# A change to a kernel

A Trainium2 kernel in raw Bass. Each change is traced through the code before it is run; then its result is given, and at the end why.

## The inputs

From the reference program:

~~~python
kernel_name = 'mk_prb_d1_jaxref_r8_c50e51'
_drawn_inputs = setup_inputs
def setup_inputs(seed: int=0):
    np.random.seed(seed)
    _w = jnp.asarray
    def _L0_attn_setup():
        import jax, jax.numpy as jnp
        import numpy as np
        D_MODEL, N_HEADS, D_LATENT = (128, 16, 32)
        HEAD_DIM = D_MODEL // N_HEADS
        B, T = (2, 256)
        def apply_rope(x):
            Tn, D = (x.shape[1], x.shape[3])
            inv_freq = 1.0 / 10000.0 ** (jnp.arange(0, D, 2, dtype=jnp.float32) / D)
            t = jnp.arange(Tn, dtype=jnp.float32)
            freqs = jnp.outer(t, inv_freq)
            sin_f = jnp.sin(freqs)[None, :, None, :]
            cos_f = jnp.cos(freqs)[None, :, None, :]
            x1, x2 = jnp.split(x, 2, axis=-1)
            return jnp.concatenate([x1 * cos_f - x2 * sin_f, x1 * sin_f + x2 * cos_f], axis=-1)
        key = jax.random.key(seed)
        ks = jax.random.split(key, 5)
        s = lambda fan_in: 1.0 / np.sqrt(fan_in)
        return {'x': jax.random.normal(ks[0], (B, T, D_MODEL), jnp.float32), 'Wq': jax.random.normal(ks[1], (D_MODEL, D_MODEL), jnp.float32) * s(D_MODEL), 'bq': jnp.zeros((D_MODEL,), jnp.float32), 'Wkv_down': jax.random.normal(ks[2], (D_MODEL, D_LATENT), jnp.float32) * s(D_MODEL), 'bkv_down': jnp.zeros((D_LATENT,), jnp.float32), 'Wkv_up': jax.random.normal(ks[3], (D_LATENT, 2 * D_MODEL), jnp.float32) * s(D_LATENT), 'bkv_up': jnp.zeros((2 * D_MODEL,), jnp.float32), 'Wo': jax.random.normal(ks[4], (D_MODEL, D_MODEL), jnp.float32) * s(D_MODEL), 'bo': jnp.zeros((D_MODEL,), jnp.float32)}
    _L0_attn_in = _L0_attn_setup()
    def _L0_ffn_setup():
        import jax, jax.numpy as jnp
        import numpy as np
        H = 128
        E = 8
        B, S = (4, 256)
        key = jax.random.key(seed)
        k1, k2, k3, k4 = jax.random.split(key, 4)
        x = jax.random.normal(k1, (B, S, H), dtype=jnp.float32)
        wg = jax.random.normal(k2, (H, E), dtype=jnp.float32) * 0.02
        W = jax.random.normal(k3, (E, H, H), dtype=jnp.float32) * 0.02
        b = jax.random.normal(k4, (E, H), dtype=jnp.float32) * 0.02
        return {'x': x, 'wg': wg, 'W': W, 'b': b}
    _L0_ffn_in = _L0_ffn_setup()
    _d = {'L0_attn_x': _L0_attn_in['x'], 'L0_attn_Wq': _L0_attn_in['Wq'], 'L0_attn_bq': _L0_attn_in['bq'], 'L0_attn_Wkv_down': _L0_attn_in['Wkv_down'], 'L0_attn_bkv_down': _L0_attn_in['bkv_down'], 'L0_attn_Wkv_up': _L0_attn_in['Wkv_up'], 'L0_attn_bkv_up': _L0_attn_in['bkv_up'], 'L0_attn_Wo': _L0_attn_in['Wo'], 'L0_attn_bo': _L0_attn_in['bo'], 'L0_ffn_wg': _L0_ffn_in['wg'], 'L0_ffn_W': _L0_ffn_in['W'], 'L0_ffn_b': _L0_ffn_in['b']}
    _x0 = _d['L0_attn_x']
    _d['L0_attn_x'] = jax.random.normal(jax.random.fold_in(jax.random.key(seed), 1), (16, 256, 128), dtype=_x0.dtype)
    del _x0
    return _d
def setup_inputs(seed=0):
    import zlib
    import numpy as np
    out = dict(_drawn_inputs(seed))
    spreads = {'L0_attn_bq': (0.0, 0.503),
     'L0_attn_bkv_down': (0.0, 0.1),
     'L0_attn_bkv_up': (0.0, 0.1),
     'L0_attn_bo': (0.0, 0.1)}
    factors = {'L0_ffn_b': 8.0}
    for name, (base, spread) in spreads.items():
        noise = np.random.default_rng([zlib.crc32(name.encode()), seed]).standard_normal(out[name].shape)
        drawn = base * np.exp(spread * noise) if base else spread * noise
        out[name] = jnp.asarray(drawn.astype(out[name].dtype))
    for name, factor in factors.items():
        out[name] = (out[name] * factor).astype(out[name].dtype)
    return out
~~~

## The kernel

This version passes the check below. Parts that the changes do not touch are left out, as marked.

~~~python
import numpy as np
import concourse.bass as bass
from concourse import mybir
from contextlib import ExitStack
B, T, D = 16, 256, 128
NH, HD = 16, 8
LAT = 32
NE = 8
P = 128
KT = T // P
NT = B * KT
NTOK = B * T
# ... lines 13 to 15 left out
PAIRS = NH // 2
Q_STACK = ((0, 3), (1, 2), (2, 1))
K_STACK = 3, 2, 1
TERMS = 6
HROWS = TERMS * HD
SROWS = 2 * HROWS
HEADS = [0, 2, 4, 6, 1, 3, 5, 7, 8, 10, 12, 14, 9, 11, 13, 15]
DVE_HEADS = (3, 7, 9, 12, 15)
SLOTS = 18
SCORES = {0: 0, 1: 2, 2: 4, 3: 6, 5: 8, 6: 10, 7: 12, 8: 14}
# ... lines 26 to 31 stand in the diff
                       rope_cos, rope_sin, decay, ident, identb, before, onesb, head_mean, one_rows,
                       expert_rank, expert_base, spare_slot, out):
    f32, bf16, u32 = mybir.dt.float32, mybir.dt.bfloat16, mybir.dt.uint32
    ALU, ACT, AX = mybir.AluOpType, mybir.ActivationFunctionType, mybir.AxisListType
    ds = bass.ds
    ctx = ExitStack()
    with ctx:
# ... lines 39 to 42 left out
        parts_dram = nc.dram_tensor("parts_dram", (2, 3, 2, P, T), bf16, kind="Internal").ap()
# ... lines 44 to 46 left out
        wq_sb, wqr_sb = sb("wq_sb", [D, P]), sb("wqr_sb", [D, P])
        bq_sb, bqr_sb, bd_sb = sb("bq_sb", [P, 1]), sb("bqr_sb", [P, 1]), sb("bd_sb", [LAT, 1])
        wd_sb = sb("wd_sb", [D, LAT])
        wk_sb, wkr_sb, wv_sb = sb("wk_sb", [LAT + 1, P]), sb("wkr_sb", [LAT + 1, P]), sb("wv_sb", [LAT + 1, P])
        wo_sb, bo_sb = sb("wo_sb", [P, D]), sb("bo_sb", [P, D])
        wg_sb, wet_sb, be_sb = sb("wg_sb", [D, NE]), sb("wet_sb", [D, NE * D]), sb("be_sb", [P, NE * D])
        cos_sb, sin_sb = sb("cos_sb", [P, T]), sb("sin_sb", [P, T])
        decay_sb = sb("decay_sb", [P, KT * T])
# ... lines 55 to 60 left out
        xnT = sb("xnT", [D, NTOK])
# ... lines 62 to 69 left out
        pre = [sb(f"pre{i}", [P, NT, NE]) for i in range(6)]
# ... lines 71 to 75 left out
        cT = [sb(f"cT{i}", [LAT + 1, T]) for i in range(2)]
        turn1, turn2 = sb("turn1", [P, 2, T]), sb("turn2", [P, 2, T])
        qk = [sb(f"qk{i}", [P, 2, T]) for i in range(2)]
        part = [sb(f"part{i}", [P, 2, T], bf16) for i in range(3)]
# ... lines 80 to 82 left out
        csum = [sb(f"csum{i}", [LAT, 1]) for i in range(2)]
        cmean = [sb(f"cmean{i}", [LAT + 1, P]) for i in range(2)]
        ones_lat = sb("ones_lat", [LAT, P])
        Qs = [sb(f"Qs{i}", [P, PAIRS, T], bf16) for i in range(2)]
        Ks = [sb(f"Ks{i}", [P, 2, PAIRS, T], bf16) for i in range(2)]
# ... lines 88 to 91 left out
        probs = sb("probs", [P, NH, KT * T])
# ... lines 93 to 103 left out
        Mb = [bank(f"misc{i}") for i in range(3)]
# ... lines 105 to 122 left out
        rt = sem("rt")
# ... lines 124 to 127 left out
        routed = sem("routed")
        scattered = sem("scattered")
        c_done = sem("c_done")
        q_done = sem("q_done")
        mt_done = sem("mt_done")
        v_done = sem("v_done")
        k_done = sem("k_done")
# ... lines 135 to 140 left out
        c_evac = sem("c_evac")
        q_rope = sem("q_rope")
        mt_evac = sem("mt_evac")
        v_evac = sem("v_evac")
        k_rope = sem("k_rope")
# ... lines 146 to 151 left out
        cmean_done = sem("cmean_done")
# ... lines 153 to 156 left out
        y_done = sem("y_done")
        qk_done = sem("qk_done")
        rest_done = sem("rest_done")
        parts_out = sem("parts_out")
        raw_done = sem("raw_done")
        reduced = sem("reduced")
# ... lines 163 to 165 left out
        exp_done = sem("exp_done")
        mul_dve = sem("mul_dve")
        mul_pool = sem("mul_pool")
# ... lines 169 to 177 left out
        max_out = [sem(f"max_out{i}") for i in range(2)]
        stack_in = [sem(f"stack_in{i}") for i in range(2)]
        part_done = [sem(f"part_done{i}") for i in range(3)]
        block = ctx.enter_context(nc.Block())
        def count(n, most=None):
            if not isinstance(n, int):
                return n
            return max(0, n if most is None else min(n, most))
        def values_of(i, k):
            v = Va[i][:, k, :]
# ... lines 188 to 198 stand in the diff
            after_second()
            step(1, 1, None, 0)
            step(2, 0, "on", 1)
            step(3, 1, "on", 1)
            for first, last, ffn in ((2, NCH // 2, "on"), (1 + NCH // 2, B // 2 - 2, "over")):
                with eng.Fori(first, last + 1) as u:
                    step(2 * u, 0, ffn, u)
                    step(2 * u + 1, 1, ffn, u)
            for s in range(B - 2, B + 2):
                if s == B - 1:
                    after_loops()
                step(s, s % 2, "over", s // 2)
        @block.sync
        def _(sp):
            sp.wait_ge(init_dve, 1)
            sp.dma_start(slots_in[0:NTOK, :].rearrange("(a p) d -> p a d", p=P), ffn_all[:, :, :]).then_inc(zeroed, 16)
            xv = x.rearrange("b (k p) d -> p (b k) d", p=P)
            for i in range(2):
                sp.dma_start(x_all[:, i * CK:(i + 1) * CK, :], xv[:, i * CK:(i + 1) * CK, :]).then_inc(x_in[i], 16)
            with sp.Fori(2, NCH - 1, 2) as c:
                for i in range(2):
                    t = sp.snap(c * CK + i * CK)
                    sp.wait_ge(x_in[i], count(c * 8))
# ... lines 222 to 246 stand in the diff
                f = has(s)
                other = 1 - par
                c = s - 2
                at = {k: held(v) for k, v in (
                    ("s-1", s - 1), ("s-2", c), ("s+2", s + 2), ("2s", 2 * s), ("2s+1", 2 * s + 1), ("48s+96", 48 * s + 96), ("16s", 16 * s), ("16s+16", 16 * s + 16))}
                if ffn == "on":
                    first = held(c * (CK * P))
                    sp.wait_ge(scattered, 16 * NT)
                    sp.wait_ge(ft_done, count(at["s-2"]))
                    sp.dma_start(exin[:, :, :], slots_in[ds(first, CK * P), :].rearrange("(k p) d -> p k d", p=P)
# ... lines 257 to 266 stand in the diff
                    if f["attn"]:
                        sp.wait_ge(s_done, count(at["16s"]))
# ... lines 269 to 282 stand in the diff
                sp.wait_ge(res_done, count(b + 1))
                sp.dma_start(ov[:, ds(b * KT, KT), :], x_all[:, ds(b * KT, KT), :]).then_inc(out_done, 16)
            sp.wait_ge(out_done, 16 * B)
        @block.gpsimd
        def _(pool):
            for i in range(2):
                nc.gpsimd.memset(Qs[i][:, :, :].rearrange("p g t -> p (g t)").bitcast(u32), 0)
                nc.gpsimd.memset(Va[i][:, :, :], 0.0)
                last = nc.gpsimd.memset(Ks[i][:, :, :, :].rearrange("p e g t -> p (e g t)").bitcast(u32), 0)
# ... lines 292 to 295 left out
                nc.gpsimd.memset(v[:, :, 0, 8:9], 1.0)
                last = nc.gpsimd.memset(v[:, :, 1, 24:25], 1.0)
            last.then_inc(init_pool, 1)
            def step(s, par, ffn, u):
# ... lines 300 to 323 stand in the diff
                        nc.gpsimd.tensor_tensor(part[2][:, :, :], rest[:, :, :], part[1][:, :, :],
                                                op=ALU.subtract).then_inc(part_done[2], 1)
            def scatter():
                pool.wait_ge(routed, 1)
                pool.wait_ge(zeroed, 16)
                pool.wait_ge(xn_copied, NCH)
                for t in range(NT):
                    nc.gpsimd.indirect_dma_start(
                        out=slots_in[:, :], out_offset=bass.IndirectOffsetOnAxis(ap=dest_u[:, t:t + 1], axis=0),
                        in_=xn_all[:, t, :], in_offset=None).then_inc(scattered, 16)
            def gather():
                pool.wait_ge(ex_stored, 16 * NCH)
                for t in range(NT):
                    nc.gpsimd.indirect_dma_start(
                        out=ffn_all[:, t, :], out_offset=None, in_=slots_out[:, :],
                        in_offset=bass.IndirectOffsetOnAxis(ap=src_u[:, t:t + 1], axis=0)).then_inc(gathered, 16)
            pool.wait_ge(xn_done, NCH)
            pool.wait_ge(w_late, 16 * 23)
            nc.gpsimd.tensor_tensor(x_all[:, :, :], x_all[:, :, :], bo_sb[:, :].unsqueeze(1).broadcast_to([P, NT, D]),
                                    op=ALU.add).then_inc(biased, 1)
            run_steps(pool, step, nothing, scatter, gather)
            pool.wait_ge(gathered, 16 * NT)
        @block.scalar
        def _(act):
            for to, src in ((id_sb, ident), (wg_sb, wg)):
                act.dma_start(to[:, :], src).then_inc(w_early, 16)
            late = [(wq_sb, wq), (wqr_sb, wqr), (bq_sb, bq), (bqr_sb, bqr), (wd_sb, wd), (bd_sb, bd), (wk_sb, wk),
                    (wkr_sb, wkr), (wv_sb, wv), (cos_sb, rope_cos), (sin_sb, rope_sin), (idb_sb, identb),
                    (before_sb, before), (onesb_sb, onesb), (hmean_sb, head_mean),
                    (rank_sb, expert_rank), (base_sb, expert_base), (spare_sb, spare_slot), (decay_sb, decay),
                    (wo_sb, wo), (bo_sb, bo.broadcast_to([P, D])), (wet_sb, wet), (be_sb, be.broadcast_to([P, NE * D]))]
            for to, src in late:
                act.dma_start(to[:, :], src).then_inc(w_late, 16)
            act.wait_ge(init_pool, 1)
            for i in range(2):
                for e in range(2):
                    act.dma_start(Ks[i][SROWS:SROWS + 4, e, :, :].rearrange("p g t -> p (g t)"),
# ... lines 361 to 363 left out
            nc.scalar.activation(std[:, :], var[:, :], ACT.Sqrt, bias=eps_sb[:, 0:1]).then_inc(std_done, 1)
            def xT_out(c, i):
                act.wait_ge(xT_done, count(c + 1))
                nc.scalar.activation(xnT[:, ds(c * (CK * P), CK * P)], Sb[i][:, :], ACT.Identity)
                act.wait_ge(lg_done, count(c - 1))
                nc.scalar.activation(xnT_ring[:, i, :], Sb[i][:, :], ACT.Identity).then_inc(xT_evac, 1)
# ... lines 370 to 376 left out
            def step(s, par, ffn, u):
                f = has(s)
                other = 1 - par
                p, a, o = s + 1, s - 1, s - 2
                for t in range(SLOTS):
                    if f["attn"] and t in SCORES:
                        for i in (SCORES[t], SCORES[t] + 1):
                            h = HEADS[i]
                            act.wait_ge(s_done, count(16 * a + i + 1))
                            if i % 4 == 0:
# ... lines 387 to 403 stand in the diff
                        act.wait_ge(mk_done, count(p - 1))
                        nc.scalar.activation(part[0][:, 1, :], qk[other][:, 1, :], ACT.Identity,
                                             accum_out=ksum[other][:, 0:1]).then_inc(part_done[0], 1)
                    if ffn == "on" and t == 3:
                        act.wait_ge(ft_done, s - 1)
                        nc.scalar.activation(exT[:, :], Mb[1][:, :], ACT.Identity).then_inc(ft_evac, 1)
# ... lines 410 to 416 stand in the diff
                        act.wait_ge(mem_done, count(s + 1))
                        act.wait_ge(gth_done, count(s))
                        nc.scalar.activation(th[:, :], Mb[0][:, 0:2 * NH], ACT.Tanh, scale=0.5).then_inc(th_done, 1)
                    if f["fin"] and t == 8:
                        act.wait_ge(o2t_done, count(o + 1))
                        nc.scalar.activation(OT[:, :], Mb[2][:, 0:T], ACT.Identity).then_inc(o2t_evac, 1)
                    if f["mx"] and t == 10:
                        act.wait_ge(v_done, count(s + 1))
                        act.wait_ge(pv_done, count(4 * (s - 1)))
                        for k in range(KT):
                            last = nc.scalar.activation(values_of(par, k),
                                                        Mb[0][:, k * P:(k + 1) * P].rearrange("p (g e d) -> p g e d", e=2, d=HD),
                                                        ACT.Identity)
                        last.then_inc(v_evac, 1)
                    if f["mx"] and t == 11:
                        act.wait_ge(mt_done, count(2 * s + 1))
# ... lines 433 to 438 stand in the diff
                        nc.scalar.activation(Oacc[:, 0, :], PVb[:, 0:T], ACT.Identity).then_inc(o_evac, 1)
            def gate_exp():
                act.wait_ge(rt_shift, 1)
                nc.scalar.activation(expl[:, :, :], shifted[:, :, :], ACT.Exp).then_inc(rt_exp, 1)
            run_steps(act, step, gate_exp, nothing)
        @block.vector
        def _(dve):
            nc.vector.memset(ffn_all[:, :, :], 0.0).then_inc(init_dve, 1)
            for i in range(2):
                nc.vector.memset(cT[i][LAT:LAT + 1, :], 1.0)
                nc.vector.memset(cmean[i][LAT:LAT + 1, :], 1.0)
            nc.vector.memset(ones_lat[:, :], 1.0)
            nc.vector.memset(eps_sb[:, :], LN_EPS).then_inc(init_dve, 1)
            def tile_stats(t):
                nc.vector.bn_stats(stats[:, ds(t, 1), :].rearrange("p a n -> p (a n)"),
                                   x_all[:, ds(t, 1), :].rearrange("p a n -> p (a n)")).then_inc(stat, 1)
# ... lines 455 to 460 left out
            nc.vector.tensor_tensor(mean2[:, :], stats[:, :, 1], stats[:, :, 4], op=ALU.add)
            nc.vector.tensor_tensor(mgap[:, :], stats[:, :, 1], stats[:, :, 4], op=ALU.subtract)
            nc.vector.tensor_tensor(ssq[:, :], stats[:, :, 2], stats[:, :, 5], op=ALU.add).then_inc(joined, 1)
            dve.wait_ge(joined, 1)
            nc.vector.tensor_scalar(mean[:, :], mean2[:, :], 0.5, None, ALU.mult)
            nc.vector.tensor_scalar(mgap2[:, :], mgap[:, :], 0.5, None, ALU.mult).then_inc(joined, 1)
            dve.wait_ge(joined, 2)
            nc.vector.tensor_tensor(msq[:, :], mgap2[:, :], mgap2[:, :], op=ALU.mult).then_inc(joined, 1)
            dve.wait_ge(joined, 3)
            nc.vector.scalar_tensor_tensor(var[:, :], ssq[:, :], 1.0 / D, msq[:, :], op0=ALU.mult,
                                           op1=ALU.add).then_inc(var_done, 1)
# ... lines 472 to 474 left out
            def normalise(c, i):
                dve.wait_ge(xT_done, count(c - 1))
                dve.wait_ge(xn_copied, count(c - 1))
                for k in range(CK):
                    t = c * CK + k
                    last = nc.vector.tensor_scalar(
                        xn_ring[:, i, k, :], x_all[:, ds(t, 1), :].rearrange("p a n -> p (a n)"),
                        mean[:, ds(t, 1)], rstd[:, ds(t, 1)], ALU.subtract, ALU.mult)
                last.then_inc(xn_done, 1)
            def keep_normalised(c, i):
                dve.wait_ge(xn_done, count(c + 1))
                nc.vector.tensor_copy(xn_all[:, ds(c * CK, CK), :], xn_ring[:, i, :, :]).then_inc(xn_copied, 1)
            def logits_out(c, i):
                dve.wait_ge(lg_done, count(c + 1))
                nc.vector.tensor_copy(logits[:, ds(c * CK, CK), :].rearrange("p k e -> p (k e)"),
# ... lines 490 to 503 left out
            def step(s, par, ffn, u):
                f = has(s)
                other = 1 - par
                p, a, o = s + 1, s - 1, s - 2
                def split_max(half):
                    n = 8 * half + 8
                    src = negmax[par][:, :, 8 * half:8 * half + 8].rearrange("p k (g e) -> p k g e", e=2)
                    to = maxparts[:, :, half, :].rearrange("p k (e l g) -> p k l g e", e=2, l=2)
                    dve.wait_ge(reduced, count(16 * s + n))
                    dve.wait_ge(mt_done, count(2 * s + half - 1))
                    nc.vector.tensor_copy(to[:, :, 0, :, :], src).then_inc(maxhi, 1)
                    dve.wait_ge(maxhi, count(2 * s + half + 1))
                    nc.vector.tensor_tensor(to[:, :, 1, :, :], src, to[:, :, 0, :, :],
                                            op=ALU.subtract).then_inc(maxlo, 1)
                for t in range(SLOTS):
                    i = t - RAW_FROM
                    if f["mx"] and i >= 0:
                        g, qt = i // 2, i % 2
                        dve.wait_ge(raw_done, count(16 * s + i + 1))
# ... lines 523 to 540 stand in the diff
                        dve.wait_ge(mem_done, count(s - 1))
                        nc.vector.tensor_scalar(mk[par][:, :], hmean_sb[:, :], ksum[par][:, 0:1], None,
                                                ALU.mult).then_inc(mk_done, 1)
                        nc.vector.tensor_scalar(cmean[par][0:LAT, :], ones_lat[:, :], csum[par][:, 0:1], 1.0 / T,
                                                ALU.mult, ALU.mult).then_inc(cmean_done, 1)
                    if f["fin"] and t == 6:
                        dve.wait_ge(otr_done, count(o + 1))
                        dve.wait_ge(o_ready, count(o))
                        otr = Mb[2][:, :].rearrange("p (h r) -> p h r", r=2 * HD)
                        nc.vector.reciprocal(rden[:, :], otr[:, :, HD]).then_inc(rden_done, 1)
                        dve.wait_ge(rden_done, count(o + 1))
                        nc.vector.tensor_tensor(Oraw[:, :, :], otr[:, :, 0:HD],
                                                rden[:, :].unsqueeze(2).broadcast_to([P, 2 * NH, HD]),
                                                op=ALU.mult).then_inc(o_raw, 1)
# ... lines 555 to 557 left out
                        nc.vector.tensor_tensor(Oq[:, :, :], Oraw[:, :, :], memo[par][:, :, :],
                                                op=ALU.add).then_inc(o_ready, 1)
                    if f["mx"] and t == 7:
                        dve.wait_ge(th_done, count(s + 1))
                        dve.wait_ge(memo_done, count(s))
                        nc.vector.tensor_scalar(gth[:, :], th[:, :], 0.1, 0.1, ALU.mult, ALU.add).then_inc(gth_done, 1)
                        dve.wait_ge(gth_done, count(s + 1))
                        dve.wait_ge(o_ready, count(s - 1))
                        nc.vector.tensor_tensor(
                            memo[par][:, :, :].rearrange("p (k h) d -> p k h d", k=KT),
                            Mb[0][:, P:2 * P].rearrange("p (k h d) -> p k h d", k=1, d=HD).broadcast_to([P, KT, NH, HD]),
                            gth[:, :].rearrange("p (k h d) -> p k h d", k=KT, d=1).broadcast_to([P, KT, NH, HD]),
                            op=ALU.mult).then_inc(memo_done, 1)
                    if f["attn"] and t in DVE_SLOT:
                        i = DVE_SLOT[t]
                        h = HEADS[i]
                        dve.wait_ge(exp_done, count(16 * a + i + 1))
                        nc.vector.tensor_tensor(probs[:, h, :], probs[:, h, :], decay_sb[:, :],
                                                op=ALU.mult).then_inc(mul_dve, 1)
                    if ffn == "on" and t == 9:
# ... lines 578 to 580 left out
                        nc.vector.tensor_tensor(
                            exout[:, :, :], Mb[0][:, :].rearrange("p (k d) -> p k d", d=D),
                            be_sb[:, ds(c * D, D)].rearrange("p (k d) -> p k d", k=1).broadcast_to([P, CK, D]),
                            op=ALU.add).then_inc(exout_done, 1)
                    if f["mx"] and t == 10:
                        split_max(0)
                    if f["fin"] and t == 12:
                        dve.wait_ge(wo_done, count(o + 1))
# ... lines 589 to 594 stand in the diff
                seq = [0]
                def then(ins):
                    seq[0] += 1
                    ins.then_inc(rt, 1)
                    dve.wait_ge(rt, seq[0])
# ... lines 600 to 608 left out
                then(nc.vector.tensor_tensor(rank[:, :, :], hit[:, :, :], each(rank_sb), op=ALU.mult))
# ... lines 610 to 613 left out
                then(nc.vector.tensor_copy(pre[0][:, :, :], Xb[1][:, 0:NT * NE].rearrange("p (t e) -> p t e", e=NE)))
                for i in range(5):
                    d = 1 << i
                    nc.vector.tensor_copy(pre[i + 1][:, 0:d, :], pre[i][:, 0:d, :])
                    then(nc.vector.tensor_tensor(pre[i + 1][:, d:NT, :], pre[i][:, d:NT, :], pre[i][:, 0:NT - d, :], op=ALU.add))
                v = Xb[0][:, 0:NT * NE].rearrange("p (t e) -> p t e", e=NE)
                nc.vector.tensor_copy(where[:, 0:1, :], v[:, 0:1, :])
                then(nc.vector.tensor_tensor(where[:, 1:NT, :], v[:, 1:NT, :], pre[5][:, 0:NT - 1, :], op=ALU.add))
                then(nc.vector.tensor_tensor(picked[:, :, :], where[:, :, :], mask[:, :, :], op=ALU.mult))
                then(nc.vector.tensor_reduce(place[:, :], picked[:, :, :], axis=AX.X, op=ALU.add))
                then(nc.vector.tensor_tensor(based[:, :, :], mask[:, :, :], each(base_sb), op=ALU.mult))
                then(nc.vector.tensor_reduce(first[:, :], based[:, :, :], axis=AX.X, op=ALU.add))
                then(nc.vector.tensor_scalar(keep[:, :], place[:, :], float(CAP), None, ALU.is_lt))
                then(nc.vector.tensor_tensor(slot[:, :], first[:, :], place[:, :], op=ALU.add))
                then(nc.vector.tensor_tensor(kept_slot[:, :], slot[:, :], keep[:, :], op=ALU.mult))
                nc.vector.tensor_copy(src_u[:, :], kept_slot[:, :])
                then(nc.vector.tensor_tensor(off[:, :], slot[:, :], spare_sb[:, :], op=ALU.subtract))
                then(nc.vector.tensor_tensor(dest[:, :], off[:, :], keep[:, :], op=ALU.mult))
                then(nc.vector.tensor_tensor(dest2[:, :], dest[:, :], spare_sb[:, :], op=ALU.add))
                nc.vector.tensor_copy(dest_u[:, :], dest2[:, :]).then_inc(routed, 1)
                dve.wait_ge(rt_exp, 1)
                then(nc.vector.tensor_reduce(denom[:, :], expl[:, :, :], axis=AX.X, op=ALU.add))
                then(nc.vector.reciprocal(invden[:, :], denom[:, :]))
                then(nc.vector.tensor_tensor(gate[:, :], invden[:, :], keep[:, :], op=ALU.mult))
            run_steps(dve, step, route, nothing)
            dve.wait_ge(gathered, 16 * NT)
            dve.wait_ge(y_done, B)
            with dve.Fori(0, B) as b:
                for k in range(KT):
                    t = b * KT + k
                    xa = x_all[:, ds(t, 1), :].rearrange("p a n -> p (a n)")
                    last = nc.vector.scalar_tensor_tensor(xa, ffn_all[:, ds(t, 1), :].rearrange("p a n -> p (a n)"),
                                                          gate[:, ds(t, 1)], xa, op0=ALU.mult, op1=ALU.add)
                last.then_inc(res_done, 1)
        @block.tensor
        def _(pe):
# ... lines 650 to 676 left out
            pe.wait_ge(w_late, 16 * 23)
            pe.wait_ge(init_dve, 2)
            pe.wait_ge(init_pool, 2)
            pe.wait_ge(one_rows_in, 64)
# ... lines 681 to 687 stand in the diff
                    half, e = g // 2, g % 2
                    done = [i for i in range(NH) if i < 4 * g + 4]
                    pe.wait_ge(mul_pool, count(b * (NH - len(DVE_HEADS)) + sum(i not in DVE_HEADS for i in done)))
                    pe.wait_ge(mul_dve, count(b * len(DVE_HEADS) + sum(i in DVE_HEADS for i in done)))
                    if e == 0:
                        pe.wait_ge(o_evac, count(2 * b + half))
                    for k in range(KT):
                        for j, h in enumerate(heads):
                            last = nc.tensor.matmul(PVb[32 * j:32 * j + 32, half * T:(half + 1) * T],
                                                    Va[slot][:, k, 32 * h:32 * h + 32],
                                                    probs[:, h, k * T:(k + 1) * T],
                                                    start=(e == 0 and k == 0), stop=(e == 1 and k == KT - 1))
                    last.then_inc(pv_done, 1)
                for t in range(SLOTS):
                    if f["attn"] and t in SCORES:
                        for n in (SCORES[t], SCORES[t] + 1):
                            h = HEADS[n]
# ... lines 705 to 707 left out
                            pe.wait_ge(exp_done, count(16 * a + n - 1))
                            for k in range(KT):
                                last = nc.tensor.matmul(Sb[n % 2][:, k * T:(k + 1) * T],
                                                        Ks[other][:, e, g, k * P:(k + 1) * P], Qs[other][:, g, :],
                                                        start=True, stop=True)
                            last.then_inc(s_done, 1)
                    if f["mx"] and t >= RAW_FROM:
                        i = t - RAW_FROM
                        g, q = i // 2, i % 2
                        if i == 0:
                            pe.wait_ge(stack_in[par], count(192 * (u + 1)))
# ... lines 719 to 733 stand in the diff
                        for k in range(KT):
# ... lines 735 to 746 stand in the diff
                        for k in range(CK):
                            last = nc.tensor.transpose(Mb[1][:, k * P:(k + 1) * P], exin[:, k, :], id_sb[:, :])
                        last.then_inc(ft_done, 1)
                    if f["fin"] and t == 4:
                        pv(o, par, 3)
                    if f["fin"] and t == 5:
                        pe.wait_ge(mt_evac, count(2 * s, 2 * B))
                        pe.wait_ge(o_evac, count(2 * o + 2))
                        for q in range(KT):
                            for half in range(2):
                                at = (2 * q + half) * P
                                last = nc.tensor.transpose(Mb[2][:, at:at + P], Oacc[:, half, q * P:(q + 1) * P], id_sb[:, :])
                        last.then_inc(otr_done, 1)
                    if f["mx"] and t == 6:
                        pe.wait_ge(c_evac, count(s + 2, B))
                        pe.wait_ge(v_evac, count(s, B))
                        pe.wait_ge(mk_done, count(s + 1))
                        for k in range(KT):
                            nc.tensor.matmul(Mb[0][:, k * NH:(k + 1) * NH], qk[par][:, 0, k * P:(k + 1) * P], mk[par][:, :],
                                             start=True, stop=True)
                        pe.wait_ge(cmean_done, count(s + 1))
                        nc.tensor.matmul(Mb[0][:, P:2 * P], cmean[par][:, :], wv_sb[:, :], start=True,
                                         stop=True).then_inc(mem_done, 1)
                    if f["fin"] and t == 8:
                        pe.wait_ge(o_ready, count(o + 1))
                        for k in range(KT):
                            last = nc.tensor.transpose(Mb[2][:, k * P:(k + 1) * P],
                                                       Oq[:, k * NH:(k + 1) * NH, :].rearrange("p h d -> p (h d)"), id_sb[:, :])
                        last.then_inc(o2t_done, 1)
                    if ffn == "on" and t == 8:
                        pe.wait_ge(memo_done, count(s + 1, B))
                        pe.wait_ge(ft_evac, s - 1)
                        for k in range(CK):
                            last = nc.tensor.matmul(Mb[0][:, k * D:(k + 1) * D], exT[:, k * P:(k + 1) * P],
                                                    wet_sb[:, ds((s - 2) * D, D)], start=True, stop=True)
                        last.then_inc(fo_done, 1)
                    if f["mx"] and t == 10:
                        pe.wait_ge(memo_done, count(s + 1, B))
                        pe.wait_ge(exout_done, experts_now)
                        pe.wait_ge(c_evac, count(s + 1))
                        for k in range(KT):
                            last = nc.tensor.matmul(Mb[0][:, k * P:(k + 1) * P], cT[par][:, k * P:(k + 1) * P], wv_sb[:, :],
                                                    start=True, stop=True)
                        last.then_inc(v_done, 1)
                    if f["fin"] and t == 11:
                        pe.wait_ge(k_rope, count(s + 2, B))
                        pe.wait_ge(ft_evac, experts_now)
                        pe.wait_ge(o2t_evac, count(o + 1))
                        for k in range(KT):
                            last = nc.tensor.matmul(Mb[1][:, k * D:(k + 1) * D], OT[:, k * P:(k + 1) * P], wo_sb[:, :],
                                                    start=True, stop=True)
                        last.then_inc(wo_done, 1)
                    if f["mx"] and t == 11:
                        pe.wait_ge(mt_evac, count(2 * s, 2 * B))
                        pe.wait_ge(o2t_evac, count(s - 1, B))
                        pe.wait_ge(maxlo, count(2 * s + 1))
                        for k in range(KT):
# ... lines 804 to 809 stand in the diff
                pe.wait_ge(mask_done, 1)
                pe.wait_ge(lg_copied, NCH)
                mb = maskb[:, :, :].rearrange("p t e -> p (t e)")
                nc.tensor.matmul(Xb[0][:, 0:NT * NE], before_sb[:, :], mb, start=True, stop=True).then_inc(rt_pe, 1)
                nc.tensor.matmul(Xb[1][:, 0:NT * NE], onesb_sb[:, :], mb, start=True, stop=True).then_inc(rt_pe, 1)
            run_steps(pe, step, count_tokens, nothing)
ROWS = np.arange(P).reshape(PAIRS, 2, HD).transpose(1, 2, 0).reshape(-1)
def _tables():
    bf = np.dtype("bfloat16")
    f = np.float32
    inv = (f(1.0) / np.power(f(10000.0), np.arange(0, HD, 2, dtype=f) / f(HD))).astype(f)
# ... lines 821 to 829 left out
    before = np.triu(np.ones((P, P)), 1)
    head_mean = np.repeat(np.eye(NH), HD, axis=0)[ROWS] / T
# ... lines 832 to 841 left out
def kernel(**inputs):
# ... lines 843 to 846 left out
    swap = (np.arange(NH * HD).reshape(NH, 2, HD // 2)[:, ::-1]).reshape(-1)[ROWS]
    up = np.concatenate([a["attn_Wkv_up"], a["attn_bkv_up"][None, :]])
    up = up.reshape(LAT + 1, NH, 2, HD)
    wk, wv = up[:, :, 0].reshape(LAT + 1, P), up[:, :, 1].reshape(LAT + 1, P)
# ... lines 851 to 859 left out
    for name, v in zip(names, arrs):
# ... lines 861 to 863 left out
    args.append(nc.dram_tensor("out_0_dram", (B, T, D), _mybir.dt.float32, kind="ExternalOutput").ap())
# ... lines 865 to 867 left out
~~~

## The check

Each version is built for the chip and then run in the instruction-level simulator with its race detector on. The run must end, and the outputs must be finite and agree with the reference within bounds. A version can fail by a data race, a semaphore race, a deadlock, NaN or inf, wrong values, a read of memory that it has not written, or a refusal by the build. The simulator fills memory that was never written with NaN and refuses most reads of bytes that still belong to an earlier tile.

## Change 1, to the kernel above

~~~diff
--- before.py
+++ after.py
@@ -26,6 +26,7 @@
 RAW_FROM = 2
 DVE_SLOT = {4: 3, 7: 7, 9: 9, 12: 12, 15: 15}
 PV_SLOT = {9: 0, 12: 1, 15: 2}
+CQ_SLOT, K_SLOT = 14, 16
 SCALE = float(1.0 / np.sqrt(np.float32(HD)))
 LN_EPS = 1e-5
 def mixed_block_kernel(nc, x, wq, wqr, bq, bqr, wd, bd, wk, wkr, wv, wo, bo, wg, wet, be,
@@ -188,11 +189,12 @@
             return bass.AP(v.tensor, v.offset, [v.ap[0], (64, PAIRS), (48, 2), (1, HD)])
         def has(s):
             if not isinstance(s, int):
-                return dict(proj=True, mx=True, attn=True, fin=True)
-            return dict(proj=s + 1 < B, mx=0 <= s < B, attn=0 <= s - 1 < B, fin=0 <= s - 2 < B)
+                return dict(pre=True, proj=True, mx=True, attn=True, fin=True)
+            return dict(pre=s + 2 < B, proj=-1 <= s < B - 1, mx=0 <= s < B, attn=0 <= s - 1 < B, fin=0 <= s - 2 < B)
         def nothing():
             pass
         def run_steps(eng, step, after_first=nothing, after_second=nothing, after_loops=nothing):
+            step(-2, 0, None, -1)
             step(-1, 1, None, -1)
             after_first()
             step(0, 0, None, 0)
@@ -222,25 +224,23 @@
                     sp.dma_start(x_all[:, ds(t, CK), :], xv[:, ds(t, CK), :]).then_inc(x_in[i], 16)
             def held(n):
                 return n if isinstance(n, int) else sp.snap(sp.to_reg(n), min_val=1)
-            def stack(par):
+            def stack(par, e, j):
                 row = PAIRS * T
                 one_part = 2 * P * T
-                for e in range(2):
-                    at = HROWS * e
-                    for (j, times), nk in zip(Q_STACK, K_STACK):
-                        rows = times * HD
-                        src = parts_dram[par, j, 0, e * P // 2:(e + 1) * P // 2, :]
-                        q_src = bass.AP(src.tensor, src.offset, [(0, times), (row, HD), (1, row)])
-                        sp.dma_start(Qs[par][at:at + rows, :, :].rearrange("p g t -> p (g t)"),
-                                     q_src).then_inc(stack_in[par], 16)
-                        src = parts_dram[par, 0, 1, e * P // 2:(e + 1) * P // 2, :]
-                        k_src = bass.AP(src.tensor, src.offset, [(one_part, nk), (row, HD), (1, row)])
-                        sp.dma_start(Ks[par][at:at + rows, e, :, :].rearrange("p g t -> p (g t)"),
-                                     k_src).then_inc(stack_in[par], 16)
-                        at += rows
-            def max_rows(half, par, written):
+                times, nk = Q_STACK[j][1], K_STACK[j]
+                at = HROWS * e + HD * sum(t for _, t in Q_STACK[:j])
+                rows = times * HD
+                src = parts_dram[par, j, 0, e * P // 2:(e + 1) * P // 2, :]
+                q_src = bass.AP(src.tensor, src.offset, [(0, times), (row, HD), (1, row)])
+                sp.dma_start(Qs[par][at:at + rows, :, :].rearrange("p g t -> p (g t)"),
+                             q_src).then_inc(stack_in[par], 16)
+                src = parts_dram[par, 0, 1, e * P // 2:(e + 1) * P // 2, :]
+                k_src = bass.AP(src.tensor, src.offset, [(one_part, nk), (row, HD), (1, row)])
+                sp.dma_start(Ks[par][at:at + rows, e, :, :].rearrange("p g t -> p (g t)"),
+                             k_src).then_inc(stack_in[par], 16)
+            def max_rows_out(half):
                 sp.dma_start(max_dram[half].rearrange("r g t -> (r g) t"), maxT[half][:, :]).then_inc(max_out[half], 16)
-                sp.wait_ge(max_out[half], count(written))
+            def max_rows_in(half, par):
                 n = PAIRS // 2
                 sp.dma_start(Qs[par][SROWS:SROWS + 4, n * half:n * half + n, :], max_dram[half]).then_inc(mrow_in[half], 16)
             def step(s, par, ffn, u):
@@ -257,10 +257,15 @@
                                  ).then_inc(ex_in, 16)
                 if f["attn"]:
                     sp.wait_ge(mt_evac, count(at["2s"]))
-                    max_rows(1, other, at["16s"])
+                    max_rows_out(1)
                 if f["proj"]:
-                    p = s + 1
-                    for i in range(3):
+                    sp.wait_ge(part_done[0], count(at["s+2"]))
+                    sp.dma_start(parts_dram[other, 0].rearrange("t p n -> p t n"), part[0][:, :, :]).then_inc(parts_out, 16)
+                if f["attn"]:
+                    sp.wait_ge(max_out[1], count(at["16s"]))
+                    max_rows_in(1, other)
+                if f["proj"]:
+                    for i in (1, 2):
                         sp.wait_ge(part_done[i], count(at["s+2"]))
                         sp.dma_start(parts_dram[other, i].rearrange("t p n -> p t n"), part[i][:, :, :]).then_inc(parts_out, 16)
                     sp.wait_ge(parts_out, count(at["48s+96"]))
@@ -269,14 +274,24 @@
                     else:
                         sp.wait_ge(one_rows_in, 16)
                         sp.wait_ge(init_pool, 1)
-                    stack(other)
+                    stack(other, 0, 0)
+                    stack(other, 0, 1)
+                    stack(other, 0, 2)
+                if f["mx"]:
+                    sp.wait_ge(mt_evac, count(at["2s+1"]))
+                    max_rows_out(0)
+                if f["proj"]:
+                    stack(other, 1, 0)
+                    stack(other, 1, 1)
+                if f["mx"]:
+                    sp.wait_ge(max_out[0], count(at["16s+16"]))
+                    max_rows_in(0, par)
+                if f["proj"]:
+                    stack(other, 1, 2)
                 if ffn == "on":
                     sp.wait_ge(exout_done, count(at["s-1"]))
                     sp.dma_start(slots_out[ds(first, CK * P), :].rearrange("(k p) d -> p k d", p=P), exout[:, :, :]
                                  ).then_inc(ex_stored, 16)
-                if f["mx"]:
-                    sp.wait_ge(mt_evac, count(at["2s+1"]))
-                    max_rows(0, par, at["16s+16"])
             run_steps(sp, step, nothing, nothing)
             ov = out.rearrange("b (k p) d -> p (b k) d", p=P)
             with sp.Fori(0, B) as b:
@@ -300,24 +315,24 @@
                 f = has(s)
                 other = 1 - par
                 for i in range(NH):
-                    if f["attn"] and i not in DVE_HEADS:
-                        a, h = s - 1, HEADS[i]
-                        pool.wait_ge(exp_done, count(16 * a + i + 1))
-                        nc.gpsimd.tensor_tensor(probs[:, h, :], probs[:, h, :], decay_sb[:, :],
-                                                op=ALU.mult).then_inc(mul_pool, 1)
-                    if f["proj"] and i == 1:
+                    if f["proj"] and i == 0:
                         p = s + 1
                         pool.wait_ge(q_rope, count(p + 1))
                         pool.wait_ge(k_rope, count(p + 1))
                         pool.wait_ge(mem_done, count(p - 1))
                         nc.gpsimd.tensor_tensor(qk[other][:, :, :], turn1[:, :, :], turn2[:, :, :],
                                                 op=ALU.add).then_inc(qk_done, 1)
+                    if f["attn"] and i not in DVE_HEADS:
+                        a, h = s - 1, HEADS[i]
+                        pool.wait_ge(exp_done, count(16 * a + i + 1))
+                        nc.gpsimd.tensor_tensor(probs[:, h, :], probs[:, h, :], decay_sb[:, :],
+                                                op=ALU.mult).then_inc(mul_pool, 1)
                     if f["proj"] and i == 2:
                         pool.wait_ge(part_done[0], count(p + 1))
                         pool.wait_ge(qk_done, count(p + 1))
                         nc.gpsimd.tensor_tensor(rest[:, :, :], qk[other][:, :, :], part[0][:, :, :],
                                                 op=ALU.subtract).then_inc(rest_done, 1)
-                    if f["proj"] and i == 4:
+                    if f["proj"] and i == 5:
                         pool.wait_ge(part_done[1], count(p + 1))
                         pool.wait_ge(rest_done, count(p + 1))
                         pool.wait_ge(parts_out, count(48 * p))
@@ -387,17 +402,12 @@
                                 act.wait_ge(pv_done, count(4 * (a - 1) + i // 4 + 1))
                             nc.scalar.activation(probs[:, h, :], Sb[i % 2][:, :], ACT.Exp,
                                                  scale=SCALE).then_inc(exp_done, 1)
-                    if f["proj"] and t == 0:
-                        act.wait_ge(c_done, count(p + 1))
-                        act.wait_ge(cmean_done, count(p - 1))
-                        nc.scalar.activation(cT[other][0:LAT, :], Mb[0][0:LAT, 0:T], ACT.Identity,
-                                             bias=bd_sb[:, 0:1], accum_out=csum[other][:, 0:1]).then_inc(c_evac, 1)
                     if f["attn"] and t == 0:
                         act.wait_ge(mt_done, count(2 * s))
                         act.wait_ge(mrow_in[1], count(16 * a))
                         nc.scalar.activation(maxT[1][:, :], Mb[2][0:16, 0:T // 2].bitcast(bf16),
                                              ACT.Identity).then_inc(mt_evac, 1)
-                    if f["proj"] and t == 2:
+                    if f["proj"] and t == 0:
                         act.wait_ge(qk_done, count(p + 1))
                         act.wait_ge(parts_out, count(48 * p))
                         nc.scalar.activation(part[0][:, 0, :], qk[other][:, 0, :], ACT.Identity)
@@ -410,7 +420,7 @@
                     if f["fin"] and t == 4:
                         act.wait_ge(pv_done, count(4 * o + 4))
                         nc.scalar.activation(Oacc[:, 1, :], PVb[:, T:2 * T], ACT.Identity).then_inc(o_evac, 1)
-                    if f["proj"] and t == 5:
+                    if f["proj"] and t == 2:
                         act.wait_ge(rest_done, count(p + 1))
                         nc.scalar.activation(part[1][:, :, :], rest[:, :, :], ACT.Identity).then_inc(part_done[1], 1)
                     if f["mx"] and t == 6:
@@ -433,6 +443,11 @@
                         act.wait_ge(mrow_in[0], count(16 * s))
                         nc.scalar.activation(maxT[0][:, :], Mb[2][0:16, 0:T // 2].bitcast(bf16),
                                              ACT.Identity).then_inc(mt_evac, 1)
+                    if f["pre"] and t == CQ_SLOT:
+                        act.wait_ge(c_done, count(s + 3))
+                        act.wait_ge(cmean_done, count(s + 1))
+                        nc.scalar.activation(cT[par][0:LAT, :], Mb[0][0:LAT, 0:T], ACT.Identity,
+                                             bias=bd_sb[:, 0:1], accum_out=csum[par][:, 0:1]).then_inc(c_evac, 1)
                     if f["attn"] and t == 13:
                         act.wait_ge(pv_done, count(4 * a + 2))
                         act.wait_ge(otr_done, count(a))
@@ -523,18 +538,6 @@
                         nc.vector.tensor_reduce(negmax[par][:, qt, 2 * g:2 * g + 2],
                                                 Xb[i % 2][:, :].rearrange("p (h k) -> p h k", h=2),
                                                 axis=AX.X, op=ALU.max, negate=True).then_inc(reduced, 1)
-                    if f["proj"] and t == 0:
-                        dve.wait_ge(q_done, count(p + 1))
-                        dve.wait_ge(qk_done, count(p))
-                        nc.vector.scalar_tensor_tensor(turn1[:, 0, :], Mb[1][:, 0:T], bq_sb[:, 0:1], cos_sb[:, :],
-                                                       op0=ALU.add, op1=ALU.mult)
-                        nc.vector.scalar_tensor_tensor(turn2[:, 0, :], Mb[1][:, T:2 * T], bqr_sb[:, 0:1], sin_sb[:, :],
-                                                       op0=ALU.add, op1=ALU.mult).then_inc(q_rope, 1)
-                    if f["proj"] and t == 1:
-                        dve.wait_ge(k_done, count(p + 1))
-                        nc.vector.tensor_tensor(turn1[:, 1, :], Mb[1][:, 0:T], cos_sb[:, :], op=ALU.mult)
-                        nc.vector.tensor_tensor(turn2[:, 1, :], Mb[1][:, T:2 * T], sin_sb[:, :],
-                                                op=ALU.mult).then_inc(k_rope, 1)
                     if f["mx"] and t == 2:
                         dve.wait_ge(part_done[0], count(s + 1))
                         dve.wait_ge(c_evac, count(s + 1))
@@ -589,6 +592,18 @@
                         dve.wait_ge(biased, 1)
                         xa = x_all[:, ds(o * KT, KT), :].rearrange("p k d -> p (k d)")
                         nc.vector.tensor_tensor(xa, Mb[1][:, 0:KT * D], xa, op=ALU.add).then_inc(y_done, 1)
+                    if f["pre"] and t == CQ_SLOT:
+                        dve.wait_ge(q_done, count(s + 3))
+                        dve.wait_ge(qk_done, count(s + 2))
+                        nc.vector.scalar_tensor_tensor(turn1[:, 0, :], Mb[1][:, 0:T], bq_sb[:, 0:1], cos_sb[:, :],
+                                                       op0=ALU.add, op1=ALU.mult)
+                        nc.vector.scalar_tensor_tensor(turn2[:, 0, :], Mb[1][:, T:2 * T], bqr_sb[:, 0:1], sin_sb[:, :],
+                                                       op0=ALU.add, op1=ALU.mult).then_inc(q_rope, 1)
+                    if f["pre"] and t == K_SLOT:
+                        dve.wait_ge(k_done, count(s + 3))
+                        nc.vector.tensor_tensor(turn1[:, 1, :], Mb[1][:, 0:T], cos_sb[:, :], op=ALU.mult)
+                        nc.vector.tensor_tensor(turn2[:, 1, :], Mb[1][:, T:2 * T], sin_sb[:, :],
+                                                op=ALU.mult).then_inc(k_rope, 1)
                 if f["mx"]:
                     split_max(1)
             def route():
@@ -681,7 +696,7 @@
             def step(s, par, ffn, u):
                 f = has(s)
                 other = 1 - par
-                p, a, o = s + 1, s - 1, s - 2
+                p, a, o = s + 2, s - 1, s - 2
                 experts_now = count(s - 1, NCH) if ffn != "over" else NCH
                 def pv(b, slot, g):
                     heads = HEADS[4 * g:4 * g + 4]
@@ -719,15 +734,6 @@
                         pe.wait_ge(reduced, count(16 * s + i - 1))
                         nc.tensor.matmul(Xb[i % 2][:, :], Qs[par][0:SROWS, g, q * P:(q + 1) * P],
                                          Ks[par][0:SROWS, :, g, :], start=True, stop=True).then_inc(raw_done, 1)
-                    if f["proj"] and t == 0:
-                        xb = xnT[:, ds(p * T, T)]
-                        pe.wait_ge(v_evac, count(s, B))
-                        pe.wait_ge(c_evac, count(s + 1, B))
-                        nc.tensor.matmul(Mb[0][0:LAT, 0:T], wd_sb[:, :], xb, start=True, stop=True).then_inc(c_done, 1)
-                        pe.wait_ge(k_rope, count(s + 1, B))
-                        pe.wait_ge(y_done, count(s - 2, B))
-                        nc.tensor.matmul(Mb[1][:, 0:T], wq_sb[:, :], xb, start=True, stop=True)
-                        nc.tensor.matmul(Mb[1][:, T:2 * T], wqr_sb[:, :], xb, start=True, stop=True).then_inc(q_done, 1)
                     if f["attn"] and t == 0:
                         pe.wait_ge(mt_evac, count(2 * s - 1, 2 * B))
                         pe.wait_ge(maxlo, count(2 * s))
@@ -735,12 +741,6 @@
                             last = nc.tensor.transpose(Mb[2][0:16, k * P // 2:(k + 1) * P // 2].bitcast(bf16),
                                                        maxparts[:, k, 1, :], idb_sb[:, :])
                         last.then_inc(mt_done, 1)
-                    if f["proj"] and t == 1:
-                        pe.wait_ge(q_rope, count(s + 2, B))
-                        pe.wait_ge(c_evac, count(p + 1))
-                        nc.tensor.matmul(Mb[1][:, 0:T], wk_sb[:, :], cT[other][:, :], start=True, stop=True)
-                        nc.tensor.matmul(Mb[1][:, T:2 * T], wkr_sb[:, :], cT[other][:, :], start=True,
-                                         stop=True).then_inc(k_done, 1)
                     if ffn == "on" and t == 3:
                         pe.wait_ge(k_rope, count(s + 2, B))
                         pe.wait_ge(ex_in, count(16 * (s - 1)))
@@ -804,6 +804,21 @@
                             last = nc.tensor.transpose(Mb[2][0:16, k * P // 2:(k + 1) * P // 2].bitcast(bf16),
                                                        maxparts[:, k, 0, :], idb_sb[:, :])
                         last.then_inc(mt_done, 1)
+                    if f["pre"] and t == CQ_SLOT:
+                        xb = xnT[:, ds(p * T, T)]
+                        pe.wait_ge(v_evac, count(s + 1, B))
+                        pe.wait_ge(c_evac, count(s + 2, B))
+                        nc.tensor.matmul(Mb[0][0:LAT, 0:T], wd_sb[:, :], xb, start=True, stop=True).then_inc(c_done, 1)
+                        pe.wait_ge(k_rope, count(s + 2, B))
+                        pe.wait_ge(y_done, count(s - 1, B))
+                        nc.tensor.matmul(Mb[1][:, 0:T], wq_sb[:, :], xb, start=True, stop=True)
+                        nc.tensor.matmul(Mb[1][:, T:2 * T], wqr_sb[:, :], xb, start=True, stop=True).then_inc(q_done, 1)
+                    if f["pre"] and t == K_SLOT:
+                        pe.wait_ge(q_rope, count(s + 3, B))
+                        pe.wait_ge(c_evac, count(s + 3))
+                        nc.tensor.matmul(Mb[1][:, 0:T], wk_sb[:, :], cT[par][:, :], start=True, stop=True)
+                        nc.tensor.matmul(Mb[1][:, T:2 * T], wkr_sb[:, :], cT[par][:, :], start=True,
+                                         stop=True).then_inc(k_done, 1)
                     if f["attn"] and t in PV_SLOT:
                         pv(a, other, PV_SLOT[t])
             def count_tokens():
~~~

### Trace

1. Hunks in order.
 - Constants: `CQ_SLOT, K_SLOT = 14, 16`.
 - `has`: new key `pre` (s+2 < B); `proj` becomes -1 <= s < B-1. `run_steps` gains `step(-2, 0, None, -1)`.
 - SP: `stack` split per (e, j); `max_rows` split into out and in; the order of the DMAs is interleaved. Buffers: parts_dram, Qs, Ks, max_dram, maxT.
 - Pool: the `qk` add moves to i == 0 before the multiply; `part[2]` moves from i == 4 to i == 5.
 - ACT: cT evacuation moves from t 0 (step s, batch s+1) to t 14 (batch s+2, `cT[par]`, `csum[par]`); part[0] from t 2 to 0; part[1] from t 5 to 2.
 - DVE: q and k rope move to slots 14 and 16, batch s+2.
 - PE: `p = s + 2`; c/q projections at t 14, k projection at t 16, in Mb[0] and Mb[1].

2. First trips. `step(-2, 0, None, -1)`: has(-2) gives pre True (0 < 16), proj False, mx, attn and fin False. PE at t 14: p = 0, `v_evac` count(-1)=0, `c_evac` count(0)=0, c matmul, `k_rope` 0, `y_done` 0, q matmuls. K_SLOT: `q_rope` >= 1, `c_evac` >= 1. ACT: `c_done` >= s+3 = 1, `cmean_done` >= count(-1)=0. DVE: `q_done` 1, `qk_done` count(0)=0; `k_done` 1. Batch 0 goes to cT[0] with par 0, matching parity. Step -1, par 1: batch 1 into cT[1]; proj for p = 0, other = 0.
 SP step -2: `at` calls `held` on plain ints, which returns them; no flag that SP tests is set, so no DMA is issued. Is the left-out xnT production complete before? The old step -1 read batch 0 in the same program place, and batch 1 at step 0, so batch 1 is now read at step -1, before after_first. PE's producer lines before `run_steps` are left out; the ACT write `xnT[:, ds(c * (CK * P), CK * P)]` is followed by the ring write that increments xT_evac, and logits matmuls use a ring. ACT finishes that phase for all chunks before its step, and PE's CQ at step -1 follows `q_rope`/`c_evac` of batch 0, which ACT posts after its in-order xnT writes. For batch 0 the read is as before. Batch 1 therefore has an ACT-posted increment behind it.

3. Deadlock question at step -1. PE t 14 (s=-1): `c_evac` >= count(1)=1, `k_rope` >= 1, both from step -2. DVE t 14: `q_done` >= 2, `qk_done` >= 1: Pool adds batch 0 at i == 0 of its step -1, waiting `q_rope` 1, `k_rope` 1, `mem_done` count(-1). Pool's step -1 is not blocked. ACT t 0 at s=-1: `qk_done` >= 1, part[0] half 0, then `mk_done` count(p-1)=count(-1). t 2: `rest_done` 1, which Pool gives after `part_done[0]`. ACT t 14: `c_done` 2, `cmean_done` >= 0. All advance.
 DVE route follows step -1 and waits on PE count_tokens, which runs at the same place; these use Xb. PE count_tokens comes after K_SLOT at s=-1, whose `q_rope` 2 DVE posts at t 14. Closed.

4. Step 0, par 0, mx batch 0, proj batch 1, pre batch 2. DVE t 2: `part_done[0]` >= 1, `c_evac` >= 1, then mk[0] uses ksum[0], cmean[0] uses csum[0]. csum[0] is overwritten by ACT at t 14 of step 0 (batch 2) after `cmean_done` >= s+1 = 1: closed. ksum[other] at proj for p=1 is ksum[1]; its rewrite at step s waits `mk_done` count(p-1)=s, i.e. batch s-1's use. Closed.
 cT[par] is overwritten by batch s+2 at t 14. Its readers are K of batch s (long done) and the V matmul of batch s at t 10. ACT's wait `c_done` >= s+3 follows PE's `pe.wait_ge(v_evac, count(s + 1, B))`, posted after V was evacuated by ACT itself. Closed.

5. Mb[0] at t 14: the prior users are V of batch s (t 10), the expert product (t 8) and memory. `v_evac` >= s+1 covers V; V itself waited `memo_done` and `exout_done`. PE's mem matmul at t 6 of step s waits `c_evac` count(s+2): batch s+1's c, evacuated at step s-1's t 14. Closed. But expert fo at t 8 waits `memo_done` s+1, later than mem. Fine.
 Mb[1]: ft at t 3 waits `k_rope` s+2, batch s+1. wo at t 11 waits `k_rope` s+2 and `ft_evac`. Q at t 14 waits `y_done` count(s-1): y for batch o = s-2, total s-1. And if no fin but ft ran? ffn "on" begins at s=2 where fin holds, so y covers ft through wo's `ft_evac` wait. The K matmul waits `q_rope` s+3 before overwriting Mb[1]. Closed.

6. ACT part[0] at t 0 rewrites after `parts_out` >= 48*p (all 3 parts of earlier batches). part[1]'s ACT write at t 2 follows that in program order. Its reader, Pool part[2] of the previous batch, was before `parts_out` 48*p. `rest` rewritten by Pool: wait `part_done[0]` p+1, itself after `parts_out` 48p, so part[2] and part[1] of the prior batch are complete. Fine.
 turn1/turn2 rewrite: DVE waits `qk_done` >= s+2, meaning batch s+1 added. The K half is written at t 16 after it. Closed. qk[other] overwritten for batch s+1: readers of batch s-1 are PE's mem matmul (`mem_done` count(p-1)=s), part writes and rest, which Pool itself ran and which preceded part_done. Batch s-1's part[0] reading qk: ACT's `part_done[0]` was waited on by Pool. Closed.

7. Cycle across engines in the middle, s = 5. ACT t 0 order: scores exp for i=0,1, then maxT[1] evacuation, then part[0]. Pool at i == 0 adds qk first: needs `q_rope` 7, `k_rope` 7 from DVE's t 16 of step 4, and `mem_done` 5 from step 4. Available without step 5. ACT maxT[1] waits `mt_done` 10 and `mrow_in[1]` 16*4=64. PE's scores for half 1 need SP's `max_rows_in(1)`.

 ACT t 2: exp i=4,5 (SCORES {2: 4}) then part[1] waiting `rest_done` 7; Pool order: mul 0, mul 1, mul 2 (i == 2 non-DVE) then rest. Pool needs exp 0..2, posted by ACT at t 0 and t 1. Rest then needs `part_done[0]` from ACT t 0. No cycle. part[2] at i == 5 follows mul 4, 5, needing exp 4, 5, at t 2 before part[1]: fine.

8. SP order. SP sends maxT[1] out, then part[0], waits `max_out[1]`, then in. Part[0] needs ACT t 0, whose part[0] block waits for `qk_done`, `parts_out` 48*p and `mk_done` p-1. Which scores need mrow_in[1]? PE's wait is left out; half 1 holds g 4 to 7, heads 8 and up, which are HEADS index 8 onward, at t ≥ 5. SP's max-in for half 1 precedes parts 1, 2: part[1] needs ACT t 2, whose scores i=4,5 are half 0. Closed.
 Then SP waits `parts_out`, then the left-out wait before the else branch (`if` is unseen; it guards Qs/Ks reuse), then stacks e 0, then `mt_evac` 2s+1 = 11, ACT at its t 11 or 12. The stack's Qs[other] target is the batch being scored, s-1.9. That target is guarded by `sp.wait_ge(s_done, count(at["16s"]))`: 80 scores at s = 5 finish batches 0 to 4, so Qs[0] and Ks[0] are free. The e 0 stacks need nothing later, and `mt_evac` 11 depends on PE's t 11 transpose, DVE's `split_max(0)` and `reduced` 88, fed by Qs[1], stacked in step 4. No wait loops back to the remaining stack pieces, first consumed in step 6. Both halves total 6 (e, j) calls of 2 DMAs: 12*16 = 192, equal to PE's `192 * (u + 1)`. The offsets HROWS*e plus HD*(0, 3, 5) equal the old running `at`.

10. Can the DRAM bounce be overwritten early? ACT writes maxT[0] only after `mrow_in[0]` >= 16*s, so the read-back of the previous max_dram[0] has landed before `mt_evac` lets SP write it; half 1 has `mrow_in[1]` >= 16*a. Each out/in pair is still split by a full `max_out` wait, which matters because the Trainium skill's DMA page gives no order between DMAs short of the full completion count. parts_dram[other, 0] for batch s+1 overwrites batch s-1's, read by the stacks. `part_done[0]` s+2 follows `qk_done` s+2, which follows `mem_done` s; PE issued that product at t 6, after its t 2 wait on `stack_in` for batch s-1. The reads have landed.

11. Slots 14 to 16 at s = 5. PE t 14: raw i = 12 needs `reduced` 91, posted by DVE at t 12; then `v_evac` 6 (ACT t 10), `y_done` 4 (DVE t 12). DVE t 14 reduces raw 93, issued before PE's projections, then ropes q. ACT t 14 follows t 13's `pv_done` 4a+2, given by PE's t 12. PE t 15 `pv` 2 needs multiplies below index 12, past DVE's t 9. PE t 16 needs `q_rope` 8 and `c_evac` 8, both at t 14. DVE t 16's `k_done` follows. There is no backward edge.

12. Last trips. The second loop ends at u = 6, s = 13, where pre makes batch 15: p*T = 3840, ending at 4096, inside xnT. At s = 14 pre is False, proj makes batch 15; at 15 proj is False. Uncapped waits such as `c_evac` s+3 reach 16, and the PE waits on `k_rope` and `c_evac` s+2 at s ≥ 14 are capped by B. Every rope and c increment totals 16. Pool defines `p` at i == 0 before its uses at 2 and 5; Pool still touches only SBUF.

13. No value changes: the same matmuls, parities and operands are issued one step earlier. The riskiest access is the batch s+2 projection into Mb[0] and Mb[1] beside the V, expert and output users; `pe.wait_ge(v_evac, count(s + 1, B))` and `pe.wait_ge(y_done, count(s - 1, B))` close it. The left-out lines, such as the score waits, remain unseen. The forecast is a pass.

Verdict before the run: it passes the check (chance of passing: 86 in 100).

### Result

The version failed with a data race.

~~~text
PsumBankConflict: PSUM bank conflict (core 0): PE WRITE(raw0) and the earlier DVE READ(raw0) both use PSUM bank 2, partitions 0-31, and nothing orders them: the earlier instruction is DVE instruction #123 and engine PE is only synchronized with DVE instructions through #110.
Prior Instruction I-2668 : DVE TensorTensor out=[dt.float32@where_set+8:[[256, 128], [1, 248]]] in=[dt.float32@raw0_set+8:[[512, 128], [1, 248]], dt.float32@pre5_set:[[256, 128], [1, 248]]] op=AluOpType.add  update:S[rt]++1
Current Instruction I-3960 :  PE Matmult wait:S[reduced]>=0 out=[dt.float32@raw0_set:[[512, 128], [1, 512]]] in=[dt.bfloat16@Ks0_set:[[4096, 96], [2048, 2], [1, 256]], dt.bfloat16@Qs0_set:[[2048, 96], [1, 128]]] start_tensor_calc=True stop_tensor_calc=True tile_size=(128, 128) tile_position=(0, 0)  update:S[raw_done]++1
~~~

## Trying a fix

The message says PE instruction I-3960 writes raw0, bank 2, while DVE I-2668, #123, which reads `v` in `Xb[0]` for `where`, is not ordered before it; PE is synchronized with DVE only through #110. `route` and `count_tokens` run between step -1 and step 0. The first raw matmul of step 0, at t 2, waits for `reduced` at count(-1) = 0 and for `stack_in[0]`, whose batch 0 stacks were issued in step -1. Before the change, PE's t 1 block of step 0 waited for `q_rope` >= 2, which DVE posted after `route`. Moving that projection to step -1 makes `q_rope` 2 precede `route`, so the cover is lost. `Xb[1]`, read into `pre[0]` and rewritten at t 3, has the same gap. While the counts stay in `Xb`, a repair must hold PE until both reads end. `routed` is posted after both, and `count_tokens` is the natural single place.

~~~diff
--- before.py
+++ after.py
@@ -828,4 +828,5 @@
                 nc.tensor.matmul(Xb[0][:, 0:NT * NE], before_sb[:, :], mb, start=True, stop=True).then_inc(rt_pe, 1)
                 nc.tensor.matmul(Xb[1][:, 0:NT * NE], onesb_sb[:, :], mb, start=True, stop=True).then_inc(rt_pe, 1)
+                pe.wait_ge(routed, 1)
             run_steps(pe, step, count_tokens, nothing)
 ROWS = np.arange(P).reshape(PAIRS, 2, HD).transpose(1, 2, 0).reshape(-1)
~~~

`routed` has one increment, behind the `pre[0]` and `where` reads and their `rt` waits, so both raw banks are free before step 0. The new risk is a loop. The printed part of `route` before `routed` needs PE only for the two token counts, both issued before the wait, and `rt_exp` is awaited later. Left-out route lines could hold another dependence, and the early stop may hide a second lost ordering, though the printed PSUM and buffer waits recount cleanly. Chance of passing: 85 in 100.

The patched version passed the check.

The run confirms that `routed` orders both `Xb` reads before the raw products and that no wait loop forms; the patched version was not run on a chip. The patch cures the fault and keeps the whole change. `routed` comes after the slot arithmetic that follows the `where` add, so the first raw products cannot overlap that tail. The same wait would also serve at `i == 0` of step 0's raw block.

## Why change 1 failed

The rule is in the message and on the Trainium skill's PSUM page: a TensorE write and a VectorE read in one bank and quadrant must be ordered. If the two overlap on a chip, that page gives a collision error and wrong reads, hence possibly wrong slots (not run).

The trace in hindsight. Step 3 went wrong: "these use Xb. PE count_tokens comes after K_SLOT at s=-1 ... Closed." It tested only for deadlock, and never asked who overwrites Xb after `route` reads it. Step 4 ran step 0 without PE's raw products, and step 11 ran raw products only at s = 5, where `reduced` gives a real count. At s = 0, i = 0 and i = 1 both wait for `reduced` >= 0, which is no wait.

The removed block's `pe.wait_ge(q_rope, count(s + 2, B))` at t 1 was never listed with what else it ordered. Placing its DVE increment against `after_first()` in `run_steps` before and after the change would have shown the loss, all in printed lines.

Smaller slips: step 8 has the garbled "s-1.9" for the stack target. At s = 5 the target is the slot that held batch 4, to be refilled for batch 6. Step 8 also calls the wait before the `else` left out and its `if` unseen, though `if f["attn"]:` and `sp.wait_ge(s_done, count(at["16s"]))` are printed. Step 2 reads as if ACT posts `q_rope`; DVE posts it, and only `c_evac` is ACT's. The steps also skip number 9. Step 13's forecast of a pass was false, and its riskiest access, Mb, was the wrong bank family.

To carry over. When a software-pipelined stage moves an iteration earlier, across one-time code such as `route`, recheck every bank and buffer that code shares with the loop: a wait on the moved stage may have been its only ordering, and the loop's own waits may be zero on the first trip.
